# A change to a kernel

A Trainium2 kernel in Tile for eight cores. Each change is traced through the code before it is run; then its result is given, and at the end why.

## The inputs

From the reference program:

~~~python
kernel_name = 'mk_prb_d1_jaxref_r8_b21353'
~~~

The reference program's inputs, by name, type and shape, before any split over the cores:

~~~text
L0_attn_x: bfloat16 [1, 1024, 256]
L0_attn_Wqkv: bfloat16 [256, 768]
L0_attn_Wproj: bfloat16 [256, 256]
L0_attn_lambda_q1: bfloat16 [8]
L0_attn_lambda_k1: bfloat16 [8]
L0_attn_lambda_q2: bfloat16 [8]
L0_attn_lambda_k2: bfloat16 [8]
L0_ffn_w_gating: bfloat16 [2, 256, 1024]
L0_ffn_w_linear: bfloat16 [1024, 256]
~~~

## The kernel

This version passes the check below.

~~~python
import math
import concourse.bass as bass
from concourse import mybir
BF = mybir.dt.bfloat16
F32 = mybir.dt.float32
U16 = mybir.dt.uint16
U32 = mybir.dt.uint32
ACT = mybir.ActivationFunctionType
OP = mybir.AluOpType
AX = mybir.AxisListType
LAMBDA_INIT = 0.8 - 0.6 * math.exp(-0.3 * (2 - 1))
EPS = 1e-5
ALL8 = ("core_a", "core_b", "hbm")
C_GELU = math.sqrt(2.0 / math.pi)
TMIN = 2.0 ** -6
def input_shard_spec():
    return {
        "L0_attn_x": (None, ALL8, None),
        "L0_ffn_w_gating": (None, None, ALL8),
        "L0_ffn_w_linear": (ALL8, None),
    }
def kernel(tc, ins, outs):
    nc = tc.nc
    x = ins["L0_attn_x"]
    wqkv = ins["L0_attn_Wqkv"]
    wproj = ins["L0_attn_Wproj"]
    wg = ins["L0_ffn_w_gating"]
    wl = ins["L0_ffn_w_linear"]
    out = outs[0]
    with (
        tc.sbuf_pool(name="cst", bufs=1) as cp,
        tc.sbuf_pool(name="wrk", bufs=3) as wp,
        tc.psum_pool(name="ps", bufs=2) as pp,
    ):
        pid = nc.gpsimd.partition_id()
        x_sb = cp.tile([128, 256], BF, name="x_sb")
        nc.sync.dma_start(out=x_sb[:], in_=x[0])
        wcat = cp.tile([128, 768], BF, name="wcat")
        nc.sync.dma_start(
            out=wcat[:, 0:512].rearrange("p (g t f) -> p g t f", g=2, t=2),
            in_=wg.rearrange("g (t p) f -> p g t f", p=128),
        )
        nc.sync.dma_start(out=wcat[:, 512:768], in_=wl[:, :])
        wqkv_sb = cp.tile([128, 2, 768], BF, name="wqkv_sb")
        nc.scalar.dma_start(out=wqkv_sb[:], in_=wqkv.rearrange("(t p) f -> p t f", p=128))
        lam_sb = cp.tile([128, 4, 8], BF, name="lam_sb")
        for i, nm in enumerate(["L0_attn_lambda_q1", "L0_attn_lambda_q2", "L0_attn_lambda_k1", "L0_attn_lambda_k2"]):
            nc.sync.dma_start(out=lam_sb[:, i, :], in_=ins[nm][:].partition_broadcast(128))
        wproj_sb = cp.tile([128, 2, 256], BF, name="wproj_sb")
        nc.scalar.dma_start(out=wproj_sb[:], in_=wproj.rearrange("(t p) f -> p t f", p=128))
        ident = cp.tile([128, 128], BF, name="ident")
        nc.gpsimd.memset(ident[:], 0.0)
        nc.gpsimd.affine_select(out=ident[:], in_=ident[:], compare_op=OP.not_equal, fill=1.0,
                                base=0, pattern=[[-1, 128]], channel_multiplier=1)
        nhalf = cp.tile([128, 16], F32, name="nhalf")
        nc.gpsimd.memset(nhalf[:], -0.5)
        v_sb = cp.tile([128, 8, 2, 17], BF, name="v_sb")
        nc.vector.memset(v_sb[:], 1.0)
        wq_pad = cp.tile([128, 2, 4, 32], BF, name="wq_pad")
        wk_pad = cp.tile([128, 2, 4, 32], BF, name="wk_pad")
        nc.vector.memset(wq_pad[:], 0.0)
        nc.vector.memset(wk_pad[:], 0.0)
        wv = cp.tile([128, 2, 32], BF, name="wv")
        every_x = cp.tile([128, 8, 256], BF, name="every_x")
        wall = cp.tile([128, 8, 768], BF, name="wall")
        groups = [[0, 1, 2, 3], [4, 5, 6], [7]]
        steps = [1, 2, 3, 4, 4, 4, 4, 3, 3, 4, 4]
        dall = [cp.tile([128, len(g), 8, 32], BF, name=f"dall{i}") for i, g in enumerate(groups)]
        every_y = cp.tile([128, 8, 256], BF, name="every_y")
        SC = 1.0 / math.sqrt(8.0)
        KR = 1.0 / (1.0 - LAMBDA_INIT) ** 2
        with (
            tc.collective(
                replica_groups=[list(range(8))],
                shared_outs=[every_x[:], wall[:], every_y[:]] + [d[:] for d in dall],
                sems=3 + len(groups),
            ) as cc,
            tc.manual_schedule(),
        ):
            sems = cc.sems
            V = nc.vector
            st = cp.tile([128, 6], F32, name="st")
            V.bn_stats(out=st[:], in_=x_sb[:])
            mv = cp.tile([128, 2], F32, name="mv")
            V.bn_aggr(out=mv[:], in_=st[:])
            ve = cp.tile([128, 1], F32, name="ve")
            V.tensor_scalar(out=ve[:], in0=mv[:, 1:2], scalar1=EPS, scalar2=None, op0=OP.add)
            rstd = cp.tile([128, 1], F32, name="rstd")
            nc.gpsimd.tensor_tensor(out=rstd[:], in0=ve[:], in1=nhalf[:, 0:1], op=OP.pow)
            xnb = cp.tile([128, 256], BF, name="xnb")
            V.tensor_scalar(out=xnb[:], in0=x_sb[:], scalar1=mv[:, 0:1], scalar2=rstd[:],
                            op0=OP.subtract, op1=OP.mult)
            pt = pp.tile([128, 2, 128], BF, name="pt", tag="A", bufs=1)
            for t in range(2):
                nc.tensor.transpose(out=pt[:, t, :], in_=xnb[:, t * 128:(t + 1) * 128], identity=ident[:])
            xn = cp.tile([128, 256], F32, name="xn")
            V.tensor_scalar(out=xn[:], in0=x_sb[:], scalar1=mv[:, 0:1], scalar2=rstd[:],
                            op0=OP.subtract, op1=OP.mult)
            xnT = cp.tile([128, 256], BF, name="xnT")
            V.tensor_copy(out=xnT[:], in_=pt[:].rearrange("p a b -> p (a b)"))
            cc.remote_dma_broadcast_einops(every_x[:], xnT[:], remote_sem=sems[0], repeat="R p f -> S p R f")
            for dst, base in ((wq_pad, 0), (wk_pad, 128)):
                for t in range(2):
                    nc.gpsimd.tensor_copy(
                        out=dst[:, :, 2 * t:2 * t + 2, 0:8],
                        in_=wqkv_sb[:, :, bass.ds(pid * 16 + (base + 256 * t), 16)].rearrange("p k (h d) -> p k h d", h=2),
                    )
            nc.gpsimd.tensor_copy(out=wv[:], in_=wqkv_sb[:, :, bass.ds(pid * 32 + 512, 32)])
            wqe = cp.tile([128, 768], U16, name="wqe")
            wqm = cp.tile([128, 768], BF, name="wqm")
            wqs = cp.tile([128, 768], BF, name="wqs")
            wq8 = cp.tile([128, 768], BF, name="wq8")
            xe = cp.tile([128, 256], U32, name="xe")
            xm = cp.tile([128, 256], F32, name="xm")
            xs = cp.tile([128, 256], BF, name="xs")
            xq = cp.tile([128, 256], BF, name="xq")
            lp = cp.tile([128, 2, 8], F32, name="lp")
            ls = cp.tile([128, 2], F32, name="ls")
            le = cp.tile([128, 2], F32, name="le")
            nlam = cp.tile([128, 1], F32, name="nlam")
            V.tensor_scalar(out=wqe[:], in0=wcat[:].bitcast(U16), scalar1=0x7F80, scalar2=None, op0=OP.bitwise_and)
            V.tensor_scalar(out=xe[:], in0=xn[:].bitcast(U32), scalar1=0x7F800000, scalar2=None, op0=OP.bitwise_and)
            V.tensor_scalar(out=wqm[:], in0=wqe[:].bitcast(BF), scalar1=TMIN, scalar2=24.0, op0=OP.max, op1=OP.mult)
            V.tensor_scalar(out=xm[:], in0=xe[:].bitcast(F32), scalar1=TMIN, scalar2=24.0, op0=OP.max, op1=OP.mult)
            V.tensor_tensor(out=wqs[:], in0=wcat[:], in1=wqm[:], op=OP.add)
            V.tensor_tensor(out=xs[:], in0=xn[:], in1=xm[:], op=OP.add)
            V.tensor_tensor(out=wq8[:], in0=wqs[:], in1=wqm[:], op=OP.subtract)
            cc.remote_dma_broadcast_einops(wall[:], wq8[:], remote_sem=sems[1], repeat="R p f -> S p R f")
            V.tensor_tensor(out=xq[:], in0=xs[:], in1=xm[:], op=OP.subtract)
            V.tensor_tensor(out=lp[:], in0=lam_sb[:, 0:2, :], in1=lam_sb[:, 2:4, :], op=OP.mult)
            pt2 = pp.tile([128, 2, 128], BF, name="pt2", tag="A", bufs=1)
            for t in range(2):
                nc.tensor.transpose(out=pt2[:, t, :], in_=xq[:, t * 128:(t + 1) * 128], identity=ident[:])
            V.reduce_sum(out=ls[:], in_=lp[:], axis=AX.X)
            nc.scalar.activation(out=le[:], in_=ls[:], func=ACT.Exp)
            xqT = cp.tile([128, 2, 128], BF, name="xqT")
            V.tensor_copy(out=xqT[:], in_=pt2[:])
            V.tensor_tensor(out=nlam[:], in0=le[:, 1:2], in1=le[:, 0:1], op=OP.subtract)
            V.tensor_scalar(out=nlam[:], in0=nlam[:], scalar1=-LAMBDA_INIT, scalar2=None, op0=OP.add)
            cc.wait_inc(sems[0], 16, acquire=[every_x[:]])
            qT = cp.tile([128, 1024], BF, name="qT")
            kT = cp.tile([128, 1024], BF, name="kT")
            ex = every_x[:].rearrange("p r (t f) -> p r t f", t=2)
            def qk_proj(r0, r1, on_act):
                n = (r1 - r0) * 128
                ps = pp.tile([128, 2, 256], F32, name="ps", tag="B", bufs=1)
                for qk, w in enumerate((wq_pad, wk_pad)):
                    for t in range(2):
                        nc.tensor.matmul(ps[:, qk, 0:n], lhsT=w[:, t].rearrange("p a b -> p (a b)"),
                                         rhs=ex[:, r0:r1, t, :], start=(t == 0), stop=(t == 1))
                if on_act:
                    nc.scalar.copy(out=qT[:, r0 * 128:r1 * 128], in_=ps[:, 0, 0:n])
                else:
                    V.tensor_copy(out=qT[:, r0 * 128:r1 * 128], in_=ps[:, 0, 0:n])
                V.tensor_copy(out=kT[:, r0 * 128:r1 * 128], in_=ps[:, 1, 0:n])
            def v_proj():
                pv = pp.tile([128, 8, 32], F32, name="pv", tag="A", bufs=1)
                for r in range(8):
                    for t in range(2):
                        nc.tensor.matmul(pv[:, r, :], lhsT=ex[:, r, t, :], rhs=wv[:, t, :],
                                         start=(t == 0), stop=(t == 1))
                V.tensor_copy(out=v_sb[:, :, :, 0:16], in_=pv[:].rearrange("p r (h d) -> p r h d", h=2))
            blocks = [(i, j) for i in range(8) for j in [i] + list(range(i))]
            cuts = [0]
            for n in steps:
                cuts.append(cuts[-1] + n)
            assert cuts[-1] == len(blocks)
            acc = {}
            first = {}
            prs = {}
            gof = {i: gi for gi, g in enumerate(groups) for i in g}
            def scores(k):
                blk = blocks[cuts[k]:cuts[k + 1]]
                sus = [pp.tile([128, 2, 4, 128], F32, name="su", tag="S", bufs=3) for _ in range(2)]
                for bi, (i, j) in enumerate(blk):
                    for p in range(2):
                        for h in range(2):
                            r = 32 * (2 * p + h)
                            nc.tensor.matmul(sus[p][:, h, bi, :], lhsT=kT[r:r + 8, j * 128:(j + 1) * 128],
                                             rhs=qT[r:r + 8, i * 128:(i + 1) * 128], start=True, stop=True)
                prs[k] = []
                for p in range(2):
                    nb = len(blk)
                    pr = wp.tile([128, 2, 4, 128], BF, name="pr", tag="pr", bufs=6)
                    nc.scalar.activation(out=pr[:, :, 0:nb, :], in_=sus[p][:, :, 0:nb, :], func=ACT.Exp, scale=SC)
                    for bi, (i, j) in enumerate(blk):
                        if i == j:
                            nc.gpsimd.affine_select(out=pr[:, :, bi, :], in_=pr[:, :, bi, :], compare_op=OP.is_ge,
                                                    fill=0.0, base=0, pattern=[[0, 2], [1, 128]], channel_multiplier=-1)
                    prs[k].append(pr)
            def values(k, p):
                blk = blocks[cuts[k]:cuts[k + 1]]
                for bi, (i, j) in enumerate(blk):
                    gi = gof[i]
                    if gi not in acc:
                        acc[gi] = pp.tile([128, 28, 17], F32, name="acc", tag="A", bufs=1)
                    for h in range(2):
                        m = (i - groups[gi][0]) * 4 + 2 * p + h
                        nc.tensor.matmul(acc[gi][:, m, :], lhsT=prs[k][p][:, h, bi, :], rhs=v_sb[:, j, h, :],
                                         start=(gi not in first), stop=(j == max(i - 1, 0)), skip_group_check=True)
                        first[gi] = True
            def normalise(gi):
                g = groups[gi]
                n = len(g)
                a = acc[gi]
                rec = wp.tile([128, n * 4], F32, name="rec", tag="rec", bufs=2)
                V.reciprocal(out=rec[:], in_=a[:, 0:n * 4, 16])
                A = wp.tile([128, n * 4, 16], F32, name="A", tag="A", bufs=2)
                V.tensor_tensor(out=A[:], in0=a[:, 0:n * 4, 0:16],
                                in1=rec[:].unsqueeze(2).to_broadcast([128, n * 4, 16]), op=OP.mult)
                Av = A[:].rearrange("p (n t h) d -> p n t (h d)", n=n, t=2)
                df = wp.tile([128, n * 2, 16], F32, name="df", tag="df", bufs=2)
                V.scalar_tensor_tensor(out=df[:].rearrange("p (n h) d -> p n (h d)", n=n), in0=Av[:, :, 1, :],
                                       scalar=nlam[:], in1=Av[:, :, 0, :], op0=OP.mult, op1=OP.add)
                sq = wp.tile([128, n * 2, 16], F32, name="sq", tag="sq", bufs=2)
                V.tensor_tensor(out=sq[:], in0=df[:], in1=df[:], op=OP.mult)
                ss = wp.tile([128, n * 2], F32, name="ss", tag="ss", bufs=2)
                V.reduce_sum(out=ss[:], in_=sq[:], axis=AX.X)
                V.tensor_scalar(out=ss[:], in0=ss[:], scalar1=KR / 16.0, scalar2=KR * EPS, op0=OP.mult, op1=OP.add)
                rr = wp.tile([128, n * 2], F32, name="rr", tag="rr", bufs=2)
                nc.gpsimd.tensor_tensor(out=rr[:], in0=ss[:], in1=nhalf[:, 0:n * 2], op=OP.pow)
                return df, rr
            def send(gi, df, rr):
                n = len(groups[gi])
                dn = wp.tile([128, n * 32], BF, name="dn", tag=f"dn{gi}", bufs=1)
                V.tensor_tensor(out=dn[:].rearrange("p (m d) -> p m d", d=16), in0=df[:],
                                in1=rr[:].unsqueeze(2).to_broadcast([128, n * 2, 16]), op=OP.mult)
                cc.remote_dma_broadcast_einops(dall[gi][:], dn[:].rearrange("p (n f) -> p n f", n=n), remote_sem=sems[3 + gi],
                                               repeat="R p n f -> S p n R f")
            gu = cp.tile([128, 2, 8, 128], BF, name="gu")
            act = cp.tile([128, 1024], BF, name="act")
            actq = cp.tile([128, 1024], BF, name="actq")
            s1 = cp.tile([128, 1024], F32, name="s1")
            s2 = cp.tile([128, 1024], F32, name="s2")
            th = cp.tile([128, 1024], F32, name="th")
            ge = cp.tile([128, 1024], BF, name="ge")
            ae = cp.tile([128, 1024], U16, name="ae")
            am = cp.tile([128, 1024], BF, name="am")
            asm = cp.tile([128, 1024], BF, name="asm")
            def ffn_up(c):
                pg = pp.tile([128, 2, 2, 128], F32, name="pg", tag="B", bufs=1)
                for hh in range(2):
                    for g in range(2):
                        for t in range(2):
                            nc.tensor.matmul(pg[:, g, hh, :],
                                             lhsT=wall[:, 2 * c + hh, (g * 2 + t) * 128:(g * 2 + t + 1) * 128],
                                             rhs=xqT[:, t, :], start=(t == 0), stop=(t == 1))
                V.tensor_copy(out=gu[:, :, 2 * c:2 * c + 2, :], in_=pg[:])
            def ffn_gelu_a(f):
                sl = slice(f * 512, (f + 1) * 512)
                gg = gu[:, 0].rearrange("p a b -> p (a b)")[:, sl]
                V.tensor_tensor(out=s1[:, sl], in0=gg, in1=gg, op=OP.mult)
                V.tensor_scalar(out=s1[:, sl], in0=s1[:, sl], scalar1=0.044715, scalar2=1.0, op0=OP.mult, op1=OP.add)
                V.tensor_tensor(out=s2[:, sl], in0=s1[:, sl], in1=gg, op=OP.mult)
                nc.scalar.activation(out=th[:, sl], in_=s2[:, sl], func=ACT.Tanh, scale=C_GELU)
            def ffn_gelu_b(f):
                sl = slice(f * 512, (f + 1) * 512)
                gg = gu[:, 0].rearrange("p a b -> p (a b)")[:, sl]
                uu = gu[:, 1].rearrange("p a b -> p (a b)")[:, sl]
                V.scalar_tensor_tensor(out=ge[:, sl], in0=th[:, sl], scalar=1.0, in1=gg, op0=OP.add, op1=OP.mult)
                V.scalar_tensor_tensor(out=act[:, sl], in0=ge[:, sl], scalar=0.5, in1=uu, op0=OP.mult, op1=OP.mult)
                V.tensor_scalar(out=ae[:, sl], in0=act[:, sl].bitcast(U16), scalar1=0x7F80, scalar2=None, op0=OP.bitwise_and)
                V.tensor_scalar(out=am[:, sl], in0=ae[:, sl].bitcast(BF), scalar1=TMIN, scalar2=24.0, op0=OP.max, op1=OP.mult)
                V.tensor_tensor(out=asm[:, sl], in0=act[:, sl], in1=am[:, sl], op=OP.add)
                V.tensor_tensor(out=actq[:, sl], in0=asm[:, sl], in1=am[:, sl], op=OP.subtract)
            def ffn_down():
                po = pp.tile([128, 256], F32, name="po", tag="B", bufs=1)
                for k in range(8):
                    nc.tensor.matmul(po[:], lhsT=actq[:, k * 128:(k + 1) * 128], rhs=wall[:, k, 512:768],
                                     start=(k == 0), stop=(k == 7))
                ff = cp.tile([128, 256], BF, name="ff")
                V.tensor_copy(out=ff[:], in_=po[:])
                yy = cp.tile([128, 256], BF, name="yy")
                V.tensor_tensor(out=yy[:], in0=ff[:], in1=x_sb[:], op=OP.add)
                cc.remote_dma_broadcast_einops(every_y[:], yy[:], remote_sem=sems[2], repeat="R p f -> S p R f")
            def project(gi, ii, tag):
                i = groups[gi][ii]
                bufs = 3 if tag == "S" else 1
                pd = pp.tile([128, 2, 128], BF, name="pd", tag=tag, bufs=bufs)
                for t in range(2):
                    nc.tensor.transpose(out=pd[:, t, :], in_=dall[gi][:, ii, 4 * t:4 * t + 4, :].rearrange("p a b -> p (a b)"),
                                        identity=ident[:])
                dT = wp.tile([128, 2, 128], BF, name="dT", tag="dT", bufs=2)
                V.tensor_copy(out=dT[:], in_=pd[:])
                pf = pp.tile([128, 256], F32, name="pf", tag=tag, bufs=bufs)
                for t in range(2):
                    nc.tensor.matmul(pf[:], lhsT=dT[:, t, :], rhs=wproj_sb[:, t, :], start=(t == 0), stop=(t == 1))
                fo = wp.tile([128, 256], BF, name="fo", tag="fo", bufs=3)
                V.tensor_tensor(out=fo[:], in0=pf[:], in1=every_y[:, i, :], op=OP.add)
                nc.sync.dma_start(out=out[0, i * 128:(i + 1) * 128, :], in_=fo[:])
            qk_proj(0, 1, True)
            scores(0)
            qk_proj(1, 2, True)
            scores(1)
            v_proj()
            qk_proj(2, 4, False)
            scores(2)
            values(0, 0)
            values(0, 1)
            qk_proj(4, 6, False)
            values(1, 0)
            scores(3)
            values(1, 1)
            qk_proj(6, 8, False)
            values(2, 0)
            cc.wait_inc(sems[1], 16, acquire=[wall[:]])
            scores(4)
            values(2, 1)
            values(3, 0)
            ffn_up(0)
            scores(5)
            values(3, 1)
            d0 = normalise(0)
            values(4, 0)
            ffn_up(1)
            scores(6)
            send(0, *d0)
            values(4, 1)
            values(5, 0)
            ffn_gelu_a(0)
            ffn_up(2)
            scores(7)
            ffn_gelu_b(0)
            values(5, 1)
            values(6, 0)
            ffn_up(3)
            scores(8)
            ffn_gelu_a(1)
            values(6, 1)
            values(7, 0)
            scores(9)
            ffn_gelu_b(1)
            values(7, 1)
            values(8, 0)
            values(8, 1)
            d1 = normalise(1)
            ffn_down()
            scores(10)
            values(9, 0)
            values(9, 1)
            send(1, *d1)
            values(10, 0)
            values(10, 1)
            cc.wait_inc(sems[2], 16, acquire=[every_y[:]])
            cc.wait_inc(sems[3], 16, acquire=[dall[0][:]])
            d2 = normalise(2)
            for ii in range(4):
                project(0, ii, "S")
            send(2, *d2)
            cc.wait_inc(sems[4], 16, acquire=[dall[1][:]])
            for ii in range(3):
                project(1, ii, "S")
            cc.wait_inc(sems[5], 16, acquire=[dall[2][:]])
            project(2, 0, "S")
~~~

## The check

Each version is built for the chip and then run in the instruction-level simulator with its race detector on. The run must end, and the outputs must be finite and agree with the reference within bounds. A version can fail by a data race, a semaphore race, a deadlock, NaN or inf, wrong values, a read of memory that it has not written, or a refusal by the build. The simulator fills memory that was never written with NaN and refuses most reads of bytes that still belong to an earlier tile. Tile gives a tile its slot at its first write; tiles of one tag take their slots in the order in which the code first writes them, while other ready work may be reordered; a deadlock over slots is found when the kernel is built.

## Change 1, to the kernel above

~~~diff
--- before.py
+++ after.py
@@ -13,6 +13,8 @@
 ALL8 = ("core_a", "core_b", "hbm")
 C_GELU = math.sqrt(2.0 / math.pi)
 TMIN = 2.0 ** -6
+SC = 1.0 / math.sqrt(8.0)
+KR = 1.0 / (1.0 - LAMBDA_INIT) ** 2
 def input_shard_spec():
     return {
         "L0_attn_x": (None, ALL8, None),
@@ -32,84 +34,99 @@
         tc.sbuf_pool(name="wrk", bufs=3) as wp,
         tc.psum_pool(name="ps", bufs=2) as pp,
     ):
-        pid = nc.gpsimd.partition_id()
+        V = nc.vector
+        G = nc.gpsimd
         x_sb = cp.tile([128, 256], BF, name="x_sb")
         nc.sync.dma_start(out=x_sb[:], in_=x[0])
+        wqkv_sb = cp.tile([128, 2, 768], BF, name="wqkv_sb")
+        wqkv_v = wqkv.rearrange("(t p) f -> p t f", p=128)
+        nc.scalar.dma_start(out=wqkv_sb[:, :, 0:512], in_=wqkv_v[:, :, 0:512])
+        nc.sync.dma_start(out=wqkv_sb[:, :, 512:768], in_=wqkv_v[:, :, 512:768])
         wcat = cp.tile([128, 768], BF, name="wcat")
         nc.sync.dma_start(
             out=wcat[:, 0:512].rearrange("p (g t f) -> p g t f", g=2, t=2),
             in_=wg.rearrange("g (t p) f -> p g t f", p=128),
         )
         nc.sync.dma_start(out=wcat[:, 512:768], in_=wl[:, :])
-        wqkv_sb = cp.tile([128, 2, 768], BF, name="wqkv_sb")
-        nc.scalar.dma_start(out=wqkv_sb[:], in_=wqkv.rearrange("(t p) f -> p t f", p=128))
         lam_sb = cp.tile([128, 4, 8], BF, name="lam_sb")
         for i, nm in enumerate(["L0_attn_lambda_q1", "L0_attn_lambda_q2", "L0_attn_lambda_k1", "L0_attn_lambda_k2"]):
             nc.sync.dma_start(out=lam_sb[:, i, :], in_=ins[nm][:].partition_broadcast(128))
         wproj_sb = cp.tile([128, 2, 256], BF, name="wproj_sb")
-        nc.scalar.dma_start(out=wproj_sb[:], in_=wproj.rearrange("(t p) f -> p t f", p=128))
+        nc.sync.dma_start(out=wproj_sb[:], in_=wproj.rearrange("(t p) f -> p t f", p=128))
         ident = cp.tile([128, 128], BF, name="ident")
-        nc.gpsimd.memset(ident[:], 0.0)
-        nc.gpsimd.affine_select(out=ident[:], in_=ident[:], compare_op=OP.not_equal, fill=1.0,
-                                base=0, pattern=[[-1, 128]], channel_multiplier=1)
+        G.memset(ident[:], 0.0)
+        G.affine_select(out=ident[:], in_=ident[:], compare_op=OP.not_equal, fill=1.0,
+                        base=0, pattern=[[-1, 128]], channel_multiplier=1)
         nhalf = cp.tile([128, 16], F32, name="nhalf")
-        nc.gpsimd.memset(nhalf[:], -0.5)
+        G.memset(nhalf[:], -0.5)
         v_sb = cp.tile([128, 8, 2, 17], BF, name="v_sb")
-        nc.vector.memset(v_sb[:], 1.0)
-        wq_pad = cp.tile([128, 2, 4, 32], BF, name="wq_pad")
-        wk_pad = cp.tile([128, 2, 4, 32], BF, name="wk_pad")
-        nc.vector.memset(wq_pad[:], 0.0)
-        nc.vector.memset(wk_pad[:], 0.0)
-        wv = cp.tile([128, 2, 32], BF, name="wv")
-        every_x = cp.tile([128, 8, 256], BF, name="every_x")
+        V.memset(v_sb[:], 1.0)
+        epsln = cp.tile([128, 1], F32, name="epsln")
+        V.memset(epsln[:], EPS)
+        epsr = cp.tile([128, 1], F32, name="epsr")
+        V.memset(epsr[:], KR * EPS)
+        qkT = cp.tile([128, 2, 1024], BF, name="qkT")
         wall = cp.tile([128, 8, 768], BF, name="wall")
+        every_y = cp.tile([128, 8, 256], BF, name="every_y")
         groups = [[0, 1, 2, 3], [4, 5, 6], [7]]
-        steps = [1, 2, 3, 4, 4, 4, 4, 3, 3, 4, 4]
-        dall = [cp.tile([128, len(g), 8, 32], BF, name=f"dall{i}") for i, g in enumerate(groups)]
-        every_y = cp.tile([128, 8, 256], BF, name="every_y")
-        SC = 1.0 / math.sqrt(8.0)
-        KR = 1.0 / (1.0 - LAMBDA_INIT) ** 2
+        steps = [2, 4, 4, 4, 4, 4, 4, 4, 4, 2]
+        dall = [cp.tile([128, len(g) * 2, 128], BF, name=f"dall{i}") for i, g in enumerate(groups)]
         with (
             tc.collective(
                 replica_groups=[list(range(8))],
-                shared_outs=[every_x[:], wall[:], every_y[:]] + [d[:] for d in dall],
-                sems=3 + len(groups),
+                shared_outs=[qkT[:], v_sb[:], wall[:], every_y[:]] + [d[:] for d in dall],
+                sems=4 + len(groups),
             ) as cc,
             tc.manual_schedule(),
         ):
-            sems = cc.sems
-            V = nc.vector
+            sqk, sv, sw, sy = cc.sems[0:4]
+            sd = cc.sems[4:]
             st = cp.tile([128, 6], F32, name="st")
             V.bn_stats(out=st[:], in_=x_sb[:])
             mv = cp.tile([128, 2], F32, name="mv")
             V.bn_aggr(out=mv[:], in_=st[:])
-            ve = cp.tile([128, 1], F32, name="ve")
-            V.tensor_scalar(out=ve[:], in0=mv[:, 1:2], scalar1=EPS, scalar2=None, op0=OP.add)
-            rstd = cp.tile([128, 1], F32, name="rstd")
-            nc.gpsimd.tensor_tensor(out=rstd[:], in0=ve[:], in1=nhalf[:, 0:1], op=OP.pow)
+            std = cp.tile([128, 1], F32, name="std")
+            nc.scalar.activation(out=std[:], in_=mv[:, 1:2], func=ACT.Sqrt, bias=epsln[:])
             xnb = cp.tile([128, 256], BF, name="xnb")
-            V.tensor_scalar(out=xnb[:], in0=x_sb[:], scalar1=mv[:, 0:1], scalar2=rstd[:],
-                            op0=OP.subtract, op1=OP.mult)
-            pt = pp.tile([128, 2, 128], BF, name="pt", tag="A", bufs=1)
+            V.tensor_scalar(out=xnb[:], in0=x_sb[:], scalar1=mv[:, 0:1], scalar2=std[:],
+                            op0=OP.subtract, op1=OP.divide)
+            pt = pp.tile([128, 2, 128], BF, name="pt", tag="B", bufs=1)
             for t in range(2):
                 nc.tensor.transpose(out=pt[:, t, :], in_=xnb[:, t * 128:(t + 1) * 128], identity=ident[:])
+            xnT = cp.tile([128, 2, 128], BF, name="xnT")
+            V.tensor_copy(out=xnT[:], in_=pt[:])
+            qks = cp.tile([128, 4, 128], BF, name="qks")
+            pqs = []
+            for t in range(2):
+                pq = pp.tile([128, 2, 128], F32, name="pq", tag="S", bufs=3)
+                for k in range(2):
+                    for c in range(2):
+                        f0 = (2 * t + k) * 128
+                        nc.tensor.matmul(pq[:, k, :], lhsT=wqkv_sb[:, c, f0:f0 + 128], rhs=xnT[:, c, :],
+                                         start=(c == 0), stop=(c == 1))
+                pqs.append(pq)
+            pvv = pp.tile([128, 256], F32, name="pvv", tag="S", bufs=3)
+            for c in range(2):
+                nc.tensor.matmul(pvv[:], lhsT=xnT[:, c, :], rhs=wqkv_sb[:, c, 512:768], start=(c == 0), stop=(c == 1))
+            vs = cp.tile([128, 256], BF, name="vs")
+            nc.scalar.copy(out=qks[:, 0:2, :], in_=pqs[0][:])
+            nc.scalar.copy(out=vs[:], in_=pvv[:])
             xn = cp.tile([128, 256], F32, name="xn")
-            V.tensor_scalar(out=xn[:], in0=x_sb[:], scalar1=mv[:, 0:1], scalar2=rstd[:],
-                            op0=OP.subtract, op1=OP.mult)
-            xnT = cp.tile([128, 256], BF, name="xnT")
-            V.tensor_copy(out=xnT[:], in_=pt[:].rearrange("p a b -> p (a b)"))
-            cc.remote_dma_broadcast_einops(every_x[:], xnT[:], remote_sem=sems[0], repeat="R p f -> S p R f")
-            for dst, base in ((wq_pad, 0), (wk_pad, 128)):
-                for t in range(2):
-                    nc.gpsimd.tensor_copy(
-                        out=dst[:, :, 2 * t:2 * t + 2, 0:8],
-                        in_=wqkv_sb[:, :, bass.ds(pid * 16 + (base + 256 * t), 16)].rearrange("p k (h d) -> p k h d", h=2),
-                    )
-            nc.gpsimd.tensor_copy(out=wv[:], in_=wqkv_sb[:, :, bass.ds(pid * 32 + 512, 32)])
+            V.tensor_scalar(out=xn[:], in0=x_sb[:], scalar1=mv[:, 0:1], scalar2=std[:],
+                            op0=OP.subtract, op1=OP.divide)
             wqe = cp.tile([128, 768], U16, name="wqe")
             wqm = cp.tile([128, 768], BF, name="wqm")
             wqs = cp.tile([128, 768], BF, name="wqs")
             wq8 = cp.tile([128, 768], BF, name="wq8")
+            V.tensor_scalar(out=wqe[:], in0=wcat[:].bitcast(U16), scalar1=0x7F80, scalar2=None, op0=OP.bitwise_and)
+            V.tensor_copy(out=qks[:, 2:4, :], in_=pqs[1][:])
+            for t in range(2):
+                for h in range(2):
+                    m = 2 * t + h
+                    cc.remote_dma_broadcast_einops(qkT[32 * m:32 * m + 8], qks[64 * h:64 * h + 64, 2 * t:2 * t + 2, :],
+                                                   remote_sem=sqk, rearrange="R (S d) k b -> S d k (R b)")
+            cc.remote_dma_broadcast_einops(v_sb[:, :, :, 0:16], vs[:].rearrange("p (h s d) -> p h s d", h=2, s=8),
+                                           remote_sem=sv, rearrange="R p h S d -> S p R h d")
             xe = cp.tile([128, 256], U32, name="xe")
             xm = cp.tile([128, 256], F32, name="xm")
             xs = cp.tile([128, 256], BF, name="xs")
@@ -118,57 +135,34 @@
             ls = cp.tile([128, 2], F32, name="ls")
             le = cp.tile([128, 2], F32, name="le")
             nlam = cp.tile([128, 1], F32, name="nlam")
-            V.tensor_scalar(out=wqe[:], in0=wcat[:].bitcast(U16), scalar1=0x7F80, scalar2=None, op0=OP.bitwise_and)
-            V.tensor_scalar(out=xe[:], in0=xn[:].bitcast(U32), scalar1=0x7F800000, scalar2=None, op0=OP.bitwise_and)
+            V.tensor_tensor(out=lp[:], in0=lam_sb[:, 0:2, :], in1=lam_sb[:, 2:4, :], op=OP.mult)
             V.tensor_scalar(out=wqm[:], in0=wqe[:].bitcast(BF), scalar1=TMIN, scalar2=24.0, op0=OP.max, op1=OP.mult)
-            V.tensor_scalar(out=xm[:], in0=xe[:].bitcast(F32), scalar1=TMIN, scalar2=24.0, op0=OP.max, op1=OP.mult)
-            V.tensor_tensor(out=wqs[:], in0=wcat[:], in1=wqm[:], op=OP.add)
-            V.tensor_tensor(out=xs[:], in0=xn[:], in1=xm[:], op=OP.add)
-            V.tensor_tensor(out=wq8[:], in0=wqs[:], in1=wqm[:], op=OP.subtract)
-            cc.remote_dma_broadcast_einops(wall[:], wq8[:], remote_sem=sems[1], repeat="R p f -> S p R f")
-            V.tensor_tensor(out=xq[:], in0=xs[:], in1=xm[:], op=OP.subtract)
-            V.tensor_tensor(out=lp[:], in0=lam_sb[:, 0:2, :], in1=lam_sb[:, 2:4, :], op=OP.mult)
-            pt2 = pp.tile([128, 2, 128], BF, name="pt2", tag="A", bufs=1)
-            for t in range(2):
-                nc.tensor.transpose(out=pt2[:, t, :], in_=xq[:, t * 128:(t + 1) * 128], identity=ident[:])
             V.reduce_sum(out=ls[:], in_=lp[:], axis=AX.X)
             nc.scalar.activation(out=le[:], in_=ls[:], func=ACT.Exp)
+            V.tensor_tensor(out=wqs[:], in0=wcat[:], in1=wqm[:], op=OP.add)
+            V.tensor_scalar(out=xe[:], in0=xn[:].bitcast(U32), scalar1=0x7F800000, scalar2=None, op0=OP.bitwise_and)
+            V.tensor_tensor(out=wq8[:], in0=wqs[:], in1=wqm[:], op=OP.subtract)
+            cc.remote_dma_broadcast_einops(wall[:], wq8[:], remote_sem=sw, repeat="R p f -> S p R f")
+            V.tensor_scalar(out=xm[:], in0=xe[:].bitcast(F32), scalar1=TMIN, scalar2=24.0, op0=OP.max, op1=OP.mult)
+            V.tensor_tensor(out=nlam[:], in0=le[:, 1:2], in1=le[:, 0:1], op=OP.subtract)
+            V.tensor_tensor(out=xs[:], in0=xn[:], in1=xm[:], op=OP.add)
+            V.tensor_scalar(out=nlam[:], in0=nlam[:], scalar1=-LAMBDA_INIT, scalar2=None, op0=OP.add)
+            V.tensor_tensor(out=xq[:], in0=xs[:], in1=xm[:], op=OP.subtract)
             xqT = cp.tile([128, 2, 128], BF, name="xqT")
-            V.tensor_copy(out=xqT[:], in_=pt2[:])
-            V.tensor_tensor(out=nlam[:], in0=le[:, 1:2], in1=le[:, 0:1], op=OP.subtract)
-            V.tensor_scalar(out=nlam[:], in0=nlam[:], scalar1=-LAMBDA_INIT, scalar2=None, op0=OP.add)
-            cc.wait_inc(sems[0], 16, acquire=[every_x[:]])
-            qT = cp.tile([128, 1024], BF, name="qT")
-            kT = cp.tile([128, 1024], BF, name="kT")
-            ex = every_x[:].rearrange("p r (t f) -> p r t f", t=2)
-            def qk_proj(r0, r1, on_act):
-                n = (r1 - r0) * 128
-                ps = pp.tile([128, 2, 256], F32, name="ps", tag="B", bufs=1)
-                for qk, w in enumerate((wq_pad, wk_pad)):
-                    for t in range(2):
-                        nc.tensor.matmul(ps[:, qk, 0:n], lhsT=w[:, t].rearrange("p a b -> p (a b)"),
-                                         rhs=ex[:, r0:r1, t, :], start=(t == 0), stop=(t == 1))
-                if on_act:
-                    nc.scalar.copy(out=qT[:, r0 * 128:r1 * 128], in_=ps[:, 0, 0:n])
-                else:
-                    V.tensor_copy(out=qT[:, r0 * 128:r1 * 128], in_=ps[:, 0, 0:n])
-                V.tensor_copy(out=kT[:, r0 * 128:r1 * 128], in_=ps[:, 1, 0:n])
-            def v_proj():
-                pv = pp.tile([128, 8, 32], F32, name="pv", tag="A", bufs=1)
-                for r in range(8):
-                    for t in range(2):
-                        nc.tensor.matmul(pv[:, r, :], lhsT=ex[:, r, t, :], rhs=wv[:, t, :],
-                                         start=(t == 0), stop=(t == 1))
-                V.tensor_copy(out=v_sb[:, :, :, 0:16], in_=pv[:].rearrange("p r (h d) -> p r h d", h=2))
+            cc.wait_inc(sqk, 64, acquire=[qkT[:]])
             blocks = [(i, j) for i in range(8) for j in [i] + list(range(i))]
             cuts = [0]
             for n in steps:
                 cuts.append(cuts[-1] + n)
             assert cuts[-1] == len(blocks)
-            acc = {}
+            acc_t = {}
             first = {}
             prs = {}
-            gof = {i: gi for gi, g in enumerate(groups) for i in g}
+            def acc_slot(i):
+                key = 1 if i == 7 else 0
+                if key not in acc_t:
+                    acc_t[key] = pp.tile([128, 4 if key else 28, 17], F32, name=f"acc{key}", tag="B" if key else "A", bufs=1)
+                return key, (0 if key else i * 4)
             def scores(k):
                 blk = blocks[cuts[k]:cuts[k + 1]]
                 sus = [pp.tile([128, 2, 4, 128], F32, name="su", tag="S", bufs=3) for _ in range(2)]
@@ -176,8 +170,8 @@
                     for p in range(2):
                         for h in range(2):
                             r = 32 * (2 * p + h)
-                            nc.tensor.matmul(sus[p][:, h, bi, :], lhsT=kT[r:r + 8, j * 128:(j + 1) * 128],
-                                             rhs=qT[r:r + 8, i * 128:(i + 1) * 128], start=True, stop=True)
+                            nc.tensor.matmul(sus[p][:, h, bi, :], lhsT=qkT[r:r + 8, 1, j * 128:(j + 1) * 128],
+                                             rhs=qkT[r:r + 8, 0, i * 128:(i + 1) * 128], start=True, stop=True)
                 prs[k] = []
                 for p in range(2):
                     nb = len(blk)
@@ -185,28 +179,26 @@
                     nc.scalar.activation(out=pr[:, :, 0:nb, :], in_=sus[p][:, :, 0:nb, :], func=ACT.Exp, scale=SC)
                     for bi, (i, j) in enumerate(blk):
                         if i == j:
-                            nc.gpsimd.affine_select(out=pr[:, :, bi, :], in_=pr[:, :, bi, :], compare_op=OP.is_ge,
-                                                    fill=0.0, base=0, pattern=[[0, 2], [1, 128]], channel_multiplier=-1)
+                            G.affine_select(out=pr[:, :, bi, :], in_=pr[:, :, bi, :], compare_op=OP.is_ge,
+                                            fill=0.0, base=0, pattern=[[0, 2], [1, 128]], channel_multiplier=-1)
                     prs[k].append(pr)
             def values(k, p):
                 blk = blocks[cuts[k]:cuts[k + 1]]
                 for bi, (i, j) in enumerate(blk):
-                    gi = gof[i]
-                    if gi not in acc:
-                        acc[gi] = pp.tile([128, 28, 17], F32, name="acc", tag="A", bufs=1)
+                    key, m0 = acc_slot(i)
                     for h in range(2):
-                        m = (i - groups[gi][0]) * 4 + 2 * p + h
-                        nc.tensor.matmul(acc[gi][:, m, :], lhsT=prs[k][p][:, h, bi, :], rhs=v_sb[:, j, h, :],
-                                         start=(gi not in first), stop=(j == max(i - 1, 0)), skip_group_check=True)
-                        first[gi] = True
-            def normalise(gi):
+                        nc.tensor.matmul(acc_t[key][:, m0 + 2 * p + h, :], lhsT=prs[k][p][:, h, bi, :], rhs=v_sb[:, j, h, :],
+                                         start=(key not in first), stop=(j == max(i - 1, 0)), skip_group_check=True)
+                        first[key] = True
+            def normalise(gi, tail):
                 g = groups[gi]
                 n = len(g)
-                a = acc[gi]
+                key, m0 = acc_slot(g[0])
+                a = acc_t[key][:, m0:m0 + 4 * n, :]
                 rec = wp.tile([128, n * 4], F32, name="rec", tag="rec", bufs=2)
-                V.reciprocal(out=rec[:], in_=a[:, 0:n * 4, 16])
+                V.reciprocal(out=rec[:], in_=a[:, :, 16])
                 A = wp.tile([128, n * 4, 16], F32, name="A", tag="A", bufs=2)
-                V.tensor_tensor(out=A[:], in0=a[:, 0:n * 4, 0:16],
+                V.tensor_tensor(out=A[:], in0=a[:, :, 0:16],
                                 in1=rec[:].unsqueeze(2).to_broadcast([128, n * 4, 16]), op=OP.mult)
                 Av = A[:].rearrange("p (n t h) d -> p n t (h d)", n=n, t=2)
                 df = wp.tile([128, n * 2, 16], F32, name="df", tag="df", bufs=2)
@@ -216,17 +208,23 @@
                 V.tensor_tensor(out=sq[:], in0=df[:], in1=df[:], op=OP.mult)
                 ss = wp.tile([128, n * 2], F32, name="ss", tag="ss", bufs=2)
                 V.reduce_sum(out=ss[:], in_=sq[:], axis=AX.X)
-                V.tensor_scalar(out=ss[:], in0=ss[:], scalar1=KR / 16.0, scalar2=KR * EPS, op0=OP.mult, op1=OP.add)
                 rr = wp.tile([128, n * 2], F32, name="rr", tag="rr", bufs=2)
-                nc.gpsimd.tensor_tensor(out=rr[:], in0=ss[:], in1=nhalf[:, 0:n * 2], op=OP.pow)
-                return df, rr
-            def send(gi, df, rr):
+                if tail:
+                    nc.scalar.activation(out=rr[:], in_=ss[:], func=ACT.Sqrt, scale=KR / 16.0, bias=epsr[:])
+                else:
+                    V.tensor_scalar(out=ss[:], in0=ss[:], scalar1=KR / 16.0, scalar2=KR * EPS, op0=OP.mult, op1=OP.add)
+                    G.tensor_tensor(out=rr[:], in0=ss[:], in1=nhalf[:, 0:n * 2], op=OP.pow)
+                return df, rr, (OP.divide if tail else OP.mult)
+            def send(gi, df, rr, op):
                 n = len(groups[gi])
                 dn = wp.tile([128, n * 32], BF, name="dn", tag=f"dn{gi}", bufs=1)
                 V.tensor_tensor(out=dn[:].rearrange("p (m d) -> p m d", d=16), in0=df[:],
-                                in1=rr[:].unsqueeze(2).to_broadcast([128, n * 2, 16]), op=OP.mult)
-                cc.remote_dma_broadcast_einops(dall[gi][:], dn[:].rearrange("p (n f) -> p n f", n=n), remote_sem=sems[3 + gi],
-                                               repeat="R p n f -> S p n R f")
+                                in1=rr[:].unsqueeze(2).to_broadcast([128, n * 2, 16]), op=op)
+                pd = pp.tile([n * 32, 128], BF, name="pd", tag="B" if gi < 2 else "A", bufs=1)
+                nc.tensor.transpose(out=pd[:], in_=dn[:], identity=ident[:])
+                dT = wp.tile([n * 32, 128], BF, name="dT", tag=f"dT{gi}", bufs=1)
+                V.tensor_copy(out=dT[:], in_=pd[:])
+                cc.remote_dma_broadcast_einops(dall[gi][:], dT[:], remote_sem=sd[gi], repeat="R (m d) b -> S (R d) m b", sizes={"d": 16})
             gu = cp.tile([128, 2, 8, 128], BF, name="gu")
             act = cp.tile([128, 1024], BF, name="act")
             actq = cp.tile([128, 1024], BF, name="actq")
@@ -237,6 +235,8 @@
             ae = cp.tile([128, 1024], U16, name="ae")
             am = cp.tile([128, 1024], BF, name="am")
             asm = cp.tile([128, 1024], BF, name="asm")
+            gg = gu[:, 0].rearrange("p a b -> p (a b)")
+            uu = gu[:, 1].rearrange("p a b -> p (a b)")
             def ffn_up(c):
                 pg = pp.tile([128, 2, 2, 128], F32, name="pg", tag="B", bufs=1)
                 for hh in range(2):
@@ -248,17 +248,14 @@
                 V.tensor_copy(out=gu[:, :, 2 * c:2 * c + 2, :], in_=pg[:])
             def ffn_gelu_a(f):
                 sl = slice(f * 512, (f + 1) * 512)
-                gg = gu[:, 0].rearrange("p a b -> p (a b)")[:, sl]
-                V.tensor_tensor(out=s1[:, sl], in0=gg, in1=gg, op=OP.mult)
+                G.tensor_tensor(out=s1[:, sl], in0=gg[:, sl], in1=gg[:, sl], op=OP.mult)
                 V.tensor_scalar(out=s1[:, sl], in0=s1[:, sl], scalar1=0.044715, scalar2=1.0, op0=OP.mult, op1=OP.add)
-                V.tensor_tensor(out=s2[:, sl], in0=s1[:, sl], in1=gg, op=OP.mult)
+                V.tensor_tensor(out=s2[:, sl], in0=s1[:, sl], in1=gg[:, sl], op=OP.mult)
                 nc.scalar.activation(out=th[:, sl], in_=s2[:, sl], func=ACT.Tanh, scale=C_GELU)
             def ffn_gelu_b(f):
                 sl = slice(f * 512, (f + 1) * 512)
-                gg = gu[:, 0].rearrange("p a b -> p (a b)")[:, sl]
-                uu = gu[:, 1].rearrange("p a b -> p (a b)")[:, sl]
-                V.scalar_tensor_tensor(out=ge[:, sl], in0=th[:, sl], scalar=1.0, in1=gg, op0=OP.add, op1=OP.mult)
-                V.scalar_tensor_tensor(out=act[:, sl], in0=ge[:, sl], scalar=0.5, in1=uu, op0=OP.mult, op1=OP.mult)
+                V.scalar_tensor_tensor(out=ge[:, sl], in0=th[:, sl], scalar=1.0, in1=gg[:, sl], op0=OP.add, op1=OP.mult)
+                V.scalar_tensor_tensor(out=act[:, sl], in0=ge[:, sl], scalar=0.5, in1=uu[:, sl], op0=OP.mult, op1=OP.mult)
                 V.tensor_scalar(out=ae[:, sl], in0=act[:, sl].bitcast(U16), scalar1=0x7F80, scalar2=None, op0=OP.bitwise_and)
                 V.tensor_scalar(out=am[:, sl], in0=ae[:, sl].bitcast(BF), scalar1=TMIN, scalar2=24.0, op0=OP.max, op1=OP.mult)
                 V.tensor_tensor(out=asm[:, sl], in0=act[:, sl], in1=am[:, sl], op=OP.add)
@@ -272,83 +269,74 @@
                 V.tensor_copy(out=ff[:], in_=po[:])
                 yy = cp.tile([128, 256], BF, name="yy")
                 V.tensor_tensor(out=yy[:], in0=ff[:], in1=x_sb[:], op=OP.add)
-                cc.remote_dma_broadcast_einops(every_y[:], yy[:], remote_sem=sems[2], repeat="R p f -> S p R f")
-            def project(gi, ii, tag):
+                cc.remote_dma_broadcast_einops(every_y[:], yy[:], remote_sem=sy, repeat="R p f -> S p R f")
+            def project(gi, ii):
                 i = groups[gi][ii]
-                bufs = 3 if tag == "S" else 1
-                pd = pp.tile([128, 2, 128], BF, name="pd", tag=tag, bufs=bufs)
-                for t in range(2):
-                    nc.tensor.transpose(out=pd[:, t, :], in_=dall[gi][:, ii, 4 * t:4 * t + 4, :].rearrange("p a b -> p (a b)"),
-                                        identity=ident[:])
-                dT = wp.tile([128, 2, 128], BF, name="dT", tag="dT", bufs=2)
-                V.tensor_copy(out=dT[:], in_=pd[:])
-                pf = pp.tile([128, 256], F32, name="pf", tag=tag, bufs=bufs)
-                for t in range(2):
-                    nc.tensor.matmul(pf[:], lhsT=dT[:, t, :], rhs=wproj_sb[:, t, :], start=(t == 0), stop=(t == 1))
-                fo = wp.tile([128, 256], BF, name="fo", tag="fo", bufs=3)
+                pf = pp.tile([128, 256], F32, name="pf", tag="S", bufs=3)
+                for h in range(2):
+                    nc.tensor.matmul(pf[:], lhsT=dall[gi][:, 2 * ii + h, :], rhs=wproj_sb[:, h, :], start=(h == 0), stop=(h == 1))
+                fo = wp.tile([128, 256], BF, name="fo", tag="fo", bufs=4)
                 V.tensor_tensor(out=fo[:], in0=pf[:], in1=every_y[:, i, :], op=OP.add)
                 nc.sync.dma_start(out=out[0, i * 128:(i + 1) * 128, :], in_=fo[:])
-            qk_proj(0, 1, True)
             scores(0)
-            qk_proj(1, 2, True)
+            pt2 = pp.tile([128, 2, 128], BF, name="pt2", tag="B", bufs=1)
+            for t in range(2):
+                nc.tensor.transpose(out=pt2[:, t, :], in_=xq[:, t * 128:(t + 1) * 128], identity=ident[:])
+            V.tensor_copy(out=xqT[:], in_=pt2[:])
             scores(1)
-            v_proj()
-            qk_proj(2, 4, False)
-            scores(2)
+            cc.wait_inc(sv, 16, acquire=[v_sb[:]])
             values(0, 0)
             values(0, 1)
-            qk_proj(4, 6, False)
+            scores(2)
             values(1, 0)
+            values(1, 1)
             scores(3)
-            values(1, 1)
-            qk_proj(6, 8, False)
+            cc.wait_inc(sw, 16, acquire=[wall[:]])
             values(2, 0)
-            cc.wait_inc(sems[1], 16, acquire=[wall[:]])
+            values(2, 1)
+            d0 = normalise(0, False)
+            ffn_up(0)
             scores(4)
-            values(2, 1)
             values(3, 0)
-            ffn_up(0)
+            values(3, 1)
+            ffn_up(1)
             scores(5)
-            values(3, 1)
-            d0 = normalise(0)
+            ffn_gelu_a(0)
             values(4, 0)
-            ffn_up(1)
+            values(4, 1)
+            ffn_up(2)
             scores(6)
             send(0, *d0)
-            values(4, 1)
+            ffn_gelu_b(0)
             values(5, 0)
-            ffn_gelu_a(0)
-            ffn_up(2)
+            values(5, 1)
+            ffn_up(3)
             scores(7)
-            ffn_gelu_b(0)
-            values(5, 1)
+            ffn_gelu_a(1)
             values(6, 0)
-            ffn_up(3)
+            values(6, 1)
             scores(8)
-            ffn_gelu_a(1)
-            values(6, 1)
+            ffn_gelu_b(1)
             values(7, 0)
+            values(7, 1)
+            d1 = normalise(1, False)
             scores(9)
-            ffn_gelu_b(1)
-            values(7, 1)
+            ffn_down()
             values(8, 0)
             values(8, 1)
-            d1 = normalise(1)
-            ffn_down()
-            scores(10)
+            send(1, *d1)
+            cc.wait_inc(sd[0], 16, acquire=[dall[0][:]])
+            cc.wait_inc(sy, 16, acquire=[every_y[:]])
             values(9, 0)
             values(9, 1)
-            send(1, *d1)
-            values(10, 0)
-            values(10, 1)
-            cc.wait_inc(sems[2], 16, acquire=[every_y[:]])
-            cc.wait_inc(sems[3], 16, acquire=[dall[0][:]])
-            d2 = normalise(2)
-            for ii in range(4):
-                project(0, ii, "S")
+            d2 = normalise(2, True)
+            for ii in range(2):
+                project(0, ii)
             send(2, *d2)
-            cc.wait_inc(sems[4], 16, acquire=[dall[1][:]])
+            for ii in range(2, 4):
+                project(0, ii)
+            cc.wait_inc(sd[1], 16, acquire=[dall[1][:]])
             for ii in range(3):
-                project(1, ii, "S")
-            cc.wait_inc(sems[5], 16, acquire=[dall[2][:]])
-            project(2, 0, "S")
+                project(1, ii)
+            cc.wait_inc(sd[2], 16, acquire=[dall[2][:]])
+            project(2, 0)
~~~

### Trace

1. Hunks in order.
   - Constants: `SC` and `KR` move to module level.
   - Setup: `pid`, `wq_pad`, `wk_pad`, `wv` and `every_x` go. `epsln`, `epsr`, `qkT` are added; the `wqkv_sb` load is split in two; `dall` becomes `[128, 2n, 128]`; `steps` becomes ten entries.
   - Collective: `v_sb` and `qkT` join `shared_outs`; the semaphores become `sqk, sv, sw, sy` and `sd`.
   - Front: Sqrt plus divide replaces pow. Each core projects its own rows (`pq`, `pvv` in tag S), then sends q, k and v.
   - `acc_slot`: blocks with i below 7 use `acc0` in tag A, i equal to 7 uses `acc1` in tag B.
   - `normalise`/`send`: a tail form with Sqrt, and a transpose before the send (`pd` in tag B or A).
   - FFN: one square moves to GpSimd. `project` loses its transposes. The call sequence is reordered.

2. Do heads still match? Old core S took columns `pid*16`, which are heads 2S and 2S+1. Now `qks[64 * h:64 * h + 64]` splits as `(S d)` with S=8 and d=8, so core S gets heads S and S+8. V splits as `(h s d)`, giving the same heads.
   On return, `"R (m d) b -> S (R d) m b"` puts feature R*16+d on partitions and m=2n+h in the free dimension. `wproj_sb[:, h, :]` holds rows h*128+R*16+d, which is head 8h+R. The renaming is consistent. Columns `f0 = (2 * t + k) * 128` give 0, 128, 256, 384, equal to the old bases 0 and 128 plus 256t.

3. Are the semaphore counts right? The passing code waits for 16 per broadcast. Four sends on `sqk` give 64, and the only wait asks 64. The others each have one send and a wait of 16. The counts agree.

4. Is everything read also written? Scores read `qkT[r:r + 8]` for r = 0, 32, 64, 96, exactly the rows sent. Column 16 of `v_sb` keeps 1.0 from `V.memset(v_sb[:], 1.0)`, and the sends cover 0:16. That memset precedes the collective that lists `v_sb[:]`. How the collective makes peers wait for it is not printed, so this is a residual risk. `epsln` and `epsr` are filled before use.

5. Is there room in PSUM? `su` is 2*4*128*4 = 4096 bytes, two banks, times 3 gives six. A and B take one each, total eight. `acc0` is 28*17*4 = 1904 bytes, within one bank. `pg` is 2048. The space fits.

6. Are operands legal? Sqrt takes a `[128,1]` bias, which the Trainium skill's ScalarE page allows. The GpSimd square reads `gu` in SBUF, not PSUM. PSUM sources have one PSUM tensor input per VectorE instruction. `dn` transposes give 128, 96 and 32 partitions. Nothing is refused on these lines.
   The source of the `dall` send has `(m d)` on partitions; how the builder splits it into DMAs is not printed.

7. Accumulation flags. `start=(key not in first)` clears once per tile. `acc0` now holds groups 0 and 1 in one bank, disjoint columns, with one start, which is the idiom the skill's PSUM page gives. `pq` closes each group before the next starts. In `su`, the h halves sit 4*128*4 = 2048 bytes apart, so different row tiles get different banks.

8. Cuts by hand: the steps 2,4,4,4,4,4,4,4,4,2 give 0,2,6,10,14,18,22,26,30,34,36. Row i starts at block i(i+1)/2, so row 7 starts at 28. Step 7 covers 26..29, therefore `values(7, 0)` does blocks 26 and 27 into `acc0` and blocks 28 and 29 into `acc1`. Group 0 ends at block 9, at the end of step 2, so `normalise(0, False)` after `values(2, 1)` is in place. Group 1 ends at 27, so `normalise(1, False)` after `values(7, 1)` is too.

9. Tag B, one slot, in code order of first writes: `pt`, `pt2`, `pg` (0), `pg` (1), `pg` (2), `pd` of `send(0)`, `pg` (3), then `acc1` in `values(7, 0)`, then `po` in `ffn_down()`, then `pd` of `send(1)`. Up to `acc1` each earlier tile has its reader straight after it: `V.tensor_copy(out=gu[...], in_=pg[:])` and `V.tensor_copy(out=dT[:], in_=pd[:])`.

10. When is `acc1` freed? It is written by `values(7)`, `values(8)` and `values(9)` (blocks 28 to 35), and last read by `normalise(2, True)`. The calls run `values(7, 1)`, `d1`, `scores(9)`, `ffn_down()`, `values(8, 0)`, and later `values(9, 1)`, `d2`. Thus `po` asks for the slot while `acc1` is live, and the work that would free `acc1` stands after `po` on the PE.

11. Can other ready work go round it? On data alone, `values(8)`, `values(9)` and `normalise(2, True)` need neither `po` nor the second `pd`: their `pr` tiles come from scores that do not use tag B. A free reordering could finish `acc1` and then admit `po`. However, the body sits under `tc.manual_schedule()`. Its exact rule is not printed.

12. What else lies between? `cc.wait_inc(sy, 16, acquire=[every_y[:]])` stands after `ffn_down()` and before `values(9, 0)`. Its increments come from every core's `yy` send, and `yy` is made from `ff`, the copy of `po`. If program order holds at that wait, the cycle is `po` waits for `acc1`, `acc1` waits for `normalise(2, True)`, that waits for `values(9)`, and that stands behind both `po` and the wait. If work is moved across, the wait itself might precede the local `yy` send; the engine carrying it is not shown.

13. Does the earlier version lean on reordering here? Its row 7 also began at 28, with cuts 0,1,3,6,10,14,18,22,25,28,32,36. The third `acc` was first written in `values(9, 0)`, after `d1 = normalise(1)`. Its tag B tiles `ps`, `pg` and `po` each had their readers in the same function. So code order alone satisfied every slot there, and gives no evidence that a blocked first write can be overtaken.

14. Tags S and A afterwards: `pf` uses S after `su` are read by Exp. `send(2, *d2)` puts `pd` in A after `normalise(1, False)` read `acc0`. Those close.

15. Weighing: head mapping, counts, flags and space hold. The one structural fault is the single B slot, held by `acc1` across `po` and `pd` of `send(1)`. In code order it cannot be released, and this would be found at the build. The doubt is whether ready work may overtake `po` under the manual schedule. The forecast is a slot deadlock, with moderate confidence.

Verdict before the run: it deadlocks (chance of passing: 27 in 100).

### Result

The version deadlocked.

~~~text
concourse.bass_interp.DeadlockException: Deadlock detected!
Tile po_659 (needed by I-660, InstMatmult from kernel.py::266) is waiting for a slot of tag 'B' of pool 'ps' (bufs=1); all of that tag's slots are held by acc1_619.
If the tiles on a line above must be live at the same time, raise bufs= for their tag or give some of them another tag.
Core 0, ins I-661, InstMatmult from kernel.py::266 deadlocked waiting for instruction I-660, InstMatmult from kernel.py::266 to start in instruction I-661
Core 0, ins I-662, InstMatmult from kernel.py::266 deadlocked waiting for instruction I-661, InstMatmult from kernel.py::266 to start in instruction I-662
Core 0, ins I-669, InstTensorCopy from kernel.py::269 deadlocked waiting for instruction I-667, InstMatmult from kernel.py::266 to complete in instruction I-669
Core 0, ins I-671, InstTensorTensor from kernel.py::271 deadlocked waiting for instruction I-669, InstTensorCopy from kernel.py::269 to complete in instruction I-671
Core 0, ins I-672, InstRemoteDMABroadcastHostgenTriggerAnt from kernel.py::272 deadlocked waiting for instruction I-671, InstTensorTensor 
~~~

## Trying a fix

Step 10 found this: `po_659`, needed by I-660 at line 266, waits for the only tag B slot, held by `acc1_619`. The `pd` of `send(1)` has the same fault. Both must move to tag A, free once `normalise(1, False)` has read `acc0`. The message is cut.

~~~diff
--- before.py
+++ after.py
@@ -221,5 +221,5 @@
                 V.tensor_tensor(out=dn[:].rearrange("p (m d) -> p m d", d=16), in0=df[:],
                                 in1=rr[:].unsqueeze(2).to_broadcast([128, n * 2, 16]), op=op)
-                pd = pp.tile([n * 32, 128], BF, name="pd", tag="B" if gi < 2 else "A", bufs=1)
+                pd = pp.tile([n * 32, 128], BF, name="pd", tag="B" if gi < 1 else "A", bufs=1)
                 nc.tensor.transpose(out=pd[:], in_=dn[:], identity=ident[:])
                 dT = wp.tile([n * 32, 128], BF, name="dT", tag=f"dT{gi}", bufs=1)
@@ -262,5 +262,5 @@
                 V.tensor_tensor(out=actq[:, sl], in0=asm[:, sl], in1=am[:, sl], op=OP.subtract)
             def ffn_down():
-                po = pp.tile([128, 256], F32, name="po", tag="B", bufs=1)
+                po = pp.tile([128, 256], F32, name="po", tag="A", bufs=1)
                 for k in range(8):
                     nc.tensor.matmul(po[:], lhsT=actq[:, k * 128:(k + 1) * 128], rhs=wall[:, k, 512:768],
~~~

Tag A becomes `acc0`, `po`, `pd` of `send(1)`, `pd` of `send(2)`, each read before the next is written; tag B ends with `acc1`. `po` takes 1024 bytes, so the total stays at eight banks. What the deadlock may have hidden is a race between the memset of `v_sb` and peers' sends, or wrong values from the `(m d)` partition split in the `dall` sends. Neither is visible in the printed lines, so passing is more likely than not. Chance of passing: 77 in 100.

The patched version stopped with an error in the simulator.

~~~text
concourse.bass_interp.WorkerFailure: Worker process crashed during simulation: 1 (exit code 1), 2 (exit code 1), 3 (exit code 1), 4 (exit code 1), 5 (exit code 1), 6 (exit code 1), 7 (exit code 1), 8 (exit code 1)
Worker 1 raised NotImplementedError: DVE TensorScalarPtr wait:S[Activation_88]>=1 out=[dt.bfloat16@xnb_148_set:[[256, 128], [1, 256]]] in=[dt.bfloat16@x_sb_103_set:[[256, 128], [1, 256]], dt.float32@mv_144_set:[[2, 128], [1, 1]], dt.float32@std_146_set:[[1, 128], [1, 1]]] op0=AluOpType.subtract reverse0=False op1=AluOpType.divide reverse1=False apply_transpose=False is_tensor_scalar_addr=False is_scalar_tensor_tensor=False is_tensor_tensor_scan=False negate_second_output=False  update:S[DVE_88]++1 layer=timed_kernel: divide has no VectorE implementation on trn2 (neuron-cc rejects it); use GpSi [cut]
(The other workers' errors are in this exception's `raised`, and on stderr.)
~~~

### A second try, on top of the first

The slot deadlock no longer shows, and the run now shows a fault it hid. Worker 1 stops at the VectorE `tensor_scalar` that writes `xnb` from `x_sb`, `mv` and `std`, with `op1=AluOpType.divide`, because divide has no VectorE implementation on trn2. The message is cut after that. Change 1 brought this in when it replaced pow and mult with Sqrt and divide. The same operator stands in the write of `xn`, and in `send(2)`, where `normalise(2, True)` returns `OP.divide` for a VectorE `tensor_tensor`. A repair has to supply the inverse root and multiply. `V.reciprocal` already runs on `rec` in this kernel, so one after each Sqrt keeps the ScalarE root that the change wanted and mends all three uses.

~~~diff
--- before.py
+++ after.py
@@ -88,7 +88,9 @@
             std = cp.tile([128, 1], F32, name="std")
             nc.scalar.activation(out=std[:], in_=mv[:, 1:2], func=ACT.Sqrt, bias=epsln[:])
+            rstd = cp.tile([128, 1], F32, name="rstd")
+            V.reciprocal(out=rstd[:], in_=std[:])
             xnb = cp.tile([128, 256], BF, name="xnb")
-            V.tensor_scalar(out=xnb[:], in0=x_sb[:], scalar1=mv[:, 0:1], scalar2=std[:],
-                            op0=OP.subtract, op1=OP.divide)
+            V.tensor_scalar(out=xnb[:], in0=x_sb[:], scalar1=mv[:, 0:1], scalar2=rstd[:],
+                            op0=OP.subtract, op1=OP.mult)
             pt = pp.tile([128, 2, 128], BF, name="pt", tag="B", bufs=1)
             for t in range(2):
@@ -113,6 +115,6 @@
             nc.scalar.copy(out=vs[:], in_=pvv[:])
             xn = cp.tile([128, 256], F32, name="xn")
-            V.tensor_scalar(out=xn[:], in0=x_sb[:], scalar1=mv[:, 0:1], scalar2=std[:],
-                            op0=OP.subtract, op1=OP.divide)
+            V.tensor_scalar(out=xn[:], in0=x_sb[:], scalar1=mv[:, 0:1], scalar2=rstd[:],
+                            op0=OP.subtract, op1=OP.mult)
             wqe = cp.tile([128, 768], U16, name="wqe")
             wqm = cp.tile([128, 768], BF, name="wqm")
@@ -212,8 +214,9 @@
                 if tail:
                     nc.scalar.activation(out=rr[:], in_=ss[:], func=ACT.Sqrt, scale=KR / 16.0, bias=epsr[:])
+                    V.reciprocal(out=rr[:], in_=rr[:])
                 else:
                     V.tensor_scalar(out=ss[:], in0=ss[:], scalar1=KR / 16.0, scalar2=KR * EPS, op0=OP.mult, op1=OP.add)
                     G.tensor_tensor(out=rr[:], in0=ss[:], in1=nhalf[:, 0:n * 2], op=OP.pow)
-                return df, rr, (OP.divide if tail else OP.mult)
+                return df, rr, OP.mult
             def send(gi, df, rr, op):
                 n = len(groups[gi])
~~~

No divide is left on VectorE. The variance plus `EPS` is positive, and so is `KR / 16.0` times the sum of squares plus `KR * EPS`, so both reciprocals are finite. `rstd` adds 32 bytes per partition, padding included, and no PSUM. Rounding shifts slightly from the divide, and returns to the multiply form of the passing kernel. The run stopped very early, so the `v_sb` memset against peers' sends, the `(m d)` split of the `dall` source and the values are still untested by it. These hold the chance down, though the code reads as consistent. Chance of passing: 77 in 100.

The patched version passed the check.

The pass confirms that both slot requests are served and that VectorE runs without a divide; it was not run on a chip. The two patches together cure both faults. `po` now waits for `normalise(1, False)` to read `acc0`, and each Sqrt gains a reciprocal. "Both must move to tag A" is too strong: `acc1` could use "A" if first written after that read. No run tested the `pd` of `send(1)` or the divide of `send(2)` alone.

## Why change 1 failed

The deciding rule, from the first message and the check's text, where `tc.manual_schedule()` holds each engine to the written order: a one-slot tile's release must not depend on work queued behind the tag's next first write. Before the change, each "B" tile was read within its own function. The second fault has its own rule, from the second message: VectorE has no divide on trn2. The starting kernel took pow on GpSimd and multiplied on VectorE.

On a chip. The build stops while the instructions are being ordered, so no program exists and nothing reaches a chip.

The trace in hindsight. The forecast of a deadlock was right. Step 10, on the block ranges of step 8, decided it.

Step 12 is false in "that stands behind both `po` and the wait" and "the engine carrying it is not shown". `cc.wait_inc` executes nothing and holds no engine here; it delays later accesses of `every_y`, which `values(9, ...)` does not touch. `values(9, ...)` stands behind `po` and, in code order, behind the `pd` of `send(1)`; it does not stand behind the wait.

Step 11 left open whether ready work may overtake `po`; the deadlock settles that it did not, since otherwise `acc1` would have been read and its slot released.

Step 6 is false in "Nothing is refused on these lines": it checked the bias and the operands of the Sqrt lines but not the operator `OP.divide` on VectorE. Step 15 is therefore false in "The one structural fault". Steps 4 and 6 also rested on unprinted builder behaviour, for the memset of `v_sb` and the `(m d)` source. The patched version keeps those lines and passed, so the check finds no race and no wrong values there.

To carry over. When a change moves a long-lived accumulator into another tag or regroups the blocks that feed it, list that tag's first writes in code order and check that each holder's last reader can run before the first write that needs its slot; with one slot that is the next one. When it swaps an operator, check that the engine has the new one.
